# A change to a kernel

A Trainium2 kernel in raw Bass. Each change is traced through the code before it is run; then its result is given, and at the end why.

## The inputs

From the reference program:

~~~python
kernel_name = 'mk_vit_tower_d1_tok_img256_r4_bb9d0c'
~~~

The reference program's inputs, by name, type and shape:

~~~text
x: float32 [32, 64, 75, 3]
L0_tok_A: float32 [75, 75]
L0_tok_W0: float32 [3, 128]
L0_tok_b0: float32 [128]
L0_tok_g0: float32 [128]
L0_tok_be0: float32 [128]
L0_tok_m0: float32 [128]
L0_tok_v0: float32 [128]
L0_tok_W1: float32 [128, 128]
L0_tok_b1: float32 [128]
L0_tok_g1: float32 [128]
L0_tok_be1: float32 [128]
L0_tok_m1: float32 [128]
L0_tok_v1: float32 [128]
L0_tok_W2: float32 [128, 64]
L0_tok_b2: float32 [64]
L0_tok_g2: float32 [64]
L0_tok_be2: float32 [64]
L0_tok_m2: float32 [64]
L0_tok_v2: float32 [64]
L0_attn_ln1_w: float32 [64]
L0_attn_ln1_b: float32 [64]
L0_attn_in_proj_w: float32 [128, 64]
L0_attn_conv_w: float32 [64, 1, 3]
L0_attn_conv_b: float32 [64]
L0_attn_ssm_B: float32 [64, 8]
L0_attn_ssm_C: float32 [64, 8]
L0_attn_ssm_D: float32 [64]
L0_attn_out_proj_w: float32 [64, 64]
L0_attn_ln2_w: float32 [64]
L0_attn_ln2_b: float32 [64]
L0_attn_fc1_w: float32 [256, 64]
L0_attn_fc1_b: float32 [256]
L0_attn_fc2_w: float32 [64, 256]
L0_attn_fc2_b: float32 [64]
L0_ffn_ln1_w: float32 [64]
L0_ffn_ln2_w: float32 [64]
L0_ffn_wq: float32 [64, 64]
L0_ffn_wk: float32 [32, 64]
L0_ffn_wv: float32 [32, 64]
L0_ffn_wo: float32 [64, 64]
L0_ffn_router_w: float32 [8, 64]
L0_ffn_w1: float32 [8, 170, 64]
L0_ffn_w2: float32 [8, 64, 170]
L0_ffn_w3: float32 [8, 170, 64]
~~~

## The kernel

This version passes the check below. Parts that the changes do not touch are left out, as marked.

~~~python
from contextlib import ExitStack
import numpy as np
import concourse.bass as bass
from concourse import mybir
F32 = mybir.dt.float32
F32R = mybir.dt.float32r
ALU = mybir.AluOpType
ACT = mybir.ActivationFunctionType
AX = mybir.AxisListType
P = 128
SEQS, T, V, CIN, C1, C = 32, 64, 75, 3, 128, 64
FRAMES = SEQS * T
TILES = FRAMES // P
PAIRS = TILES // 2
SF = 8
STEPS = P // SF
NSTEP = FRAMES // SF
HALF = SF // 2 * V
PARTS = 4
GROUP = 32
BATCH = 4
NBATCH = STEPS // BATCH
# ... lines 23 to 30 stand in the diff
def offsets(parts):
    at, out = 0, {}
    for name, n in parts:
        out[name] = (at, n)
        at += n
# ... lines 36 to 49 stand in the diff
def program(nc, x, gcn, tail, moe, out):
    ctx = ExitStack()
    with ctx:
        def sb(name, shape, dt=F32):
            return ctx.enter_context(nc.sbuf_tensor(name, shape, dt))
        def sem(name):
            return ctx.enter_context(nc.semaphore(name))
        gcn_sb = sb("gcn_sb", [P, GCN_AT["xt0"][0]])
        tail_sb = sb("tail_sb", [P, TAIL_N])
        moe_sb = sb("moe_sb", [P, MOE_N])
        def g(name, rows=P):
            at, n = GCN_AT[name]
            return gcn_sb[0:rows, at:at + n]
        def w(name, r0=0, r1=P):
            at, n = TAIL_AT[name]
            return tail_sb[r0:r1, at:at + n]
        def m(name, rows=P):
# ... lines 67 to 97 stand in the diff
        x_new = sb("x_new", [P, TILES, C])
        n_tok = sb("n_tok", [P, TILES, C])
        d_tok = sb("d_tok", [P, TILES, C])
        y_tok = sb("y_tok", [P, TILES, C])
# ... lines 102 to 108 stand in the diff
        xc_tok = sb("xc_tok", [P, PAIRS, P])
        bc = sb("bc", [P, 8])
        bcs = sb("bcs", [P, 1])
# ... lines 112 to 115 left out
        v_tok = sb("v_tok", [P, TILES, NKV * HD])
        sm, pr, pt = (b[:].rearrange("p b (h s) -> p b h s", h=NH) for b in (buf_s, buf_p, buf_t))
        mx = sb("mx", [P, TILES * NH])
# ... lines 119 to 129 stand in the diff
        oh2 = sb("oh2", [P, TILES, NE])
        tmp8 = sb("tmp8", [P, TILES, NE])
        gate = sb("gate", [P, TILES, NE])
        r_a = sb("r_a", [P, TILES])
# ... lines 134 to 141 stand in the diff
        xt0_loaded = sem("xt0_loaded")
        x_loaded, x_taken = sem("x_loaded"), sem("x_taken")
# ... lines 144 to 161 stand in the diff
        xc_turned, xc_tok_ready, cum_summed, yz_ready, mix_summed, x2_ready, hx_ready = (
            sem("xc_turned"), sem("xc_tok_ready"), sem("cum_summed"), sem("yz_ready"),
            sem("mix_summed"), sem("x2_ready"), sem("hx_ready"))
        hb_ready = sem("hb_ready")
        fc1_summed, gelu_ready, fc2_summed = sem("fc1_summed"), sem("gelu_ready"), sem("fc2_summed")
        q_summed, q_ready, k_summed, k_ready, v_summed, v_ready = (
            sem("q_summed"), sem("q_ready"), sem("k_summed"), sem("k_ready"), sem("v_summed"),
            sem("v_ready"))
        kf_summed, kb_ready, s_summed, s_masked, max_ready, exp_ready, pt_turned, pt_ready = (
            sem("kf_summed"), sem("kb_ready"), sem("s_summed"), sem("s_masked"), sem("max_ready"),
            sem("exp_ready"), sem("pt_turned"), sem("pt_ready"))
        pv_summed, y_ready, y_turned, y_ch, wo_summed, x4_ready = (
            sem("pv_summed"), sem("y_ready"), sem("y_turned"), sem("y_ch"), sem("wo_summed"),
            sem("x4_ready"))
        f_turned, f_high, f_ready, wh_ready, wl_ready = (
            sem("f_turned"), sem("f_high"), sem("f_ready"), sem("wh_ready"), sem("wl_ready"))
        lg_summed, lg_ready, lexp_ready, gate_ready = (
            sem("lg_summed"), sem("lg_ready"), sem("lexp_ready"), sem("gate_ready"))
        e1_summed, e3_summed, silu_ready, hh_ready, eo_summed, eo_weighted, out_ready, stored = (
            sem("e1_summed"), sem("e3_summed"), sem("silu_ready"), sem("hh_ready"),
            sem("eo_summed"), sem("eo_weighted"), sem("out_ready"), sem("stored"))
        dve_chain = sem("dve_chain")
        h1_ps = ps[0:V, 0:2, :]
        g_ps = ps[:, 2:4, 0:HALF]
        h2_ps = ps[:, 4:6, 0:HALF]
        xt_ps = ps[0:V, 6, 0:CIN * P]
        gx_ps = ps[0:PARTS * GROUP, 7, 0:BATCH * V]
        def banks(a, n):
            return ps[:, a:a + n, :].rearrange("p b n -> p (b n)")
# ... lines 191 to 203 stand in the diff
            for j in range(1, TILES):
                sp.wait_ge(x_taken, j)
                sp.dma_start(x_tile[:], x[j * P:(j + 1) * P, :]).then_inc(x_loaded, 16)
            sp.wait_ge(out_ready, 1)
            sp.dma_start(out.rearrange("(j p) c -> p j c", p=P), y_tok[:]).then_inc(stored, 16)
            sp.wait_ge(stored, 16)
        @block.tensor
        def _(pe):
            def turn_x(j):
                pe.wait_ge(x_loaded, 16 * (j + 1))
# ... lines 214 to 225 stand in the diff
                for v in range(2):
                    mm = pe.matmul(h1_ps[:, v, :], gx[:, slot, :], w0_r[:, v, :], start=True, stop=True)
                mm.then_inc(h1_summed, 1)
            def mix(par):
                for f in range(SF):
# ... lines 231 to 252 stand in the diff
            layer0(1)
            def tile(i, last):
                at = i * STEPS
                for s in range(STEPS):
# ... lines 257 to 280 stand in the diff
            pe.wait_ge(h2w_free, 2 + NSTEP)
            pe.wait_ge(h1_ready, NSTEP)
            for j in range(TILES):
                mm = pe.matmul(banks(0, 2)[:, j * C:(j + 1) * C], sums[:, j * P:(j + 1) * P], g("w2"),
                               start=True, stop=True)
            mm.then_inc(h_summed, 1)
            def turn_pairs(src, dst, done):
                for p in range(PAIRS):
# ... lines 289 to 295 stand in the diff
            pe.wait_ge(norm_ch, 1)
            for bank, wn in ((4, "bd_xc"), (6, "bd_z")):
                for v in range(2):
                    mm = pe.matmul(ps[:, bank + v, :], w(wn), n_ch[:, v * 512:(v + 1) * 512],
# ... lines 300 to 302 left out
            for p in range(PAIRS):
                mm = pe.transpose(banks(2, 2)[:, p * P:(p + 1) * P], xc_ch[:, p * P:(p + 1) * P], ident)
# ... lines 305 to 315 left out
            pe.wait_ge(norm_ready, 2)
            turn_pairs(n_tok, banks(4, 2), norm_turned)
            pe.wait_ge(norm_ch, 2)
# ... lines 319 to 332 left out
            pe.wait_ge(norm_ready, 3)
            turn_pairs(n_tok, banks(0, 2), norm_turned)
            pe.wait_ge(norm_ch, 3)
            for par in range(2):
                rows = slice(par * C, (par + 1) * C)
# ... lines 338 to 354 left out
            def fold_keys(n):
                par, v = n % 2, n // 2
# ... lines 357 to 360 left out
            def scores(n, k):
                a = 4 * n + k
                par, v = n % 2, n // 2
# ... lines 364 to 402 left out
            pe.wait_ge(norm_ready, 4)
            for n in range(NCHUNK):
                for k in range(CHUNK):
                    j = CHUNK * n + k
                    mm = pe.transpose(ps[:, n, k * P:(k + 1) * P],
# ... lines 408 to 410 left out
            for j in range(TILES):
                mm = pe.matmul(ps[:, 4, j * NE:(j + 1) * NE], f_r[:, j * P:(j + 1) * P].bitcast(F32),
                               w("router"), start=True, stop=True)
            mm.then_inc(lg_summed, 1)
            pe.wait_ge(wl_ready, 2)
# ... lines 416 to 439 stand in the diff
                    up(n, b)
                pe.wait_ge(hh_ready, NHB * (n + 1))
                for k in range(CHUNK):
# ... lines 443 to 457 stand in the diff
                               h1_ps.rearrange("v b n -> v (b n)"), ACT.Relu).then_inc(h1_ready, 1)
            def h2_relu(k, par):
# ... lines 460 to 474 stand in the diff
                at = i * STEPS
# ... lines 476 to 485 stand in the diff
                tile(i, False)
            tile(TILES - 1, True)
            def norm_scale(n, src, scale, bias=None):
                act.wait_ge(norm_turned, n)
                if bias is None:
# ... lines 491 to 497 stand in the diff
            act.activation(xc_pad[:, :, 2:T + 2], banks(4, 2).rearrange("p (q t) -> p q t", t=T),
                           ACT.Copy).then_inc(xc_copied, 1)
            act.wait_ge(xz_summed, 2)
            act.activation(z_ch, banks(6, 2), ACT.Silu).then_inc(z_silu, 1)
            act.wait_ge(conv_ready, 1)
            act.activation(xc_ch, cv_ch, ACT.Silu).then_inc(xc_silu, 1)
# ... lines 504 to 514 stand in the diff
            def key_blocks(n):
                act.wait_ge(kf_summed, n + 1)
                if n >= 2:
                    act.wait_ge(s_summed, 4 * (n - 1))
                for h in range(NH):
                    a = act.activation(kb[:, n % 2, :, h, :], split(ps[:, 7, :], 4), ACT.Copy,
                                       scale=w("head")[:, h:h + 1])
                a.then_inc(kb_ready, 1)
            key_blocks(0)
            for a in range(TILES + 1):
                if a % 4 == 0 and a // 4 + 1 < TILES // 4:
                    key_blocks(a // 4 + 1)
                if a < TILES:
# ... lines 528 to 530 left out
                    for h in range(NH):
                        e = act.activation(pr[:, a % 2, h, :], sm[:, a % 2, h, :], ACT.Exp,
                                           bias=nmx[:, a * NH + h:a * NH + h + 1], scale=HD ** -0.5,
                                           accum_out=den[:, a * NH + h:a * NH + h + 1])
                    e.then_inc(exp_ready, 1)
                if a >= 1:
                    act.wait_ge(pt_turned, a)
                    if a >= 3:
                        act.wait_ge(pv_summed, a - 2)
                    act.activation(pt[:, (a - 1) % 2, :, :].rearrange("p h s -> p (h s)"),
# ... lines 541 to 549 stand in the diff
                               scale=w("rms2_w")).then_inc(f_high, 1)
            act.wait_ge(lg_ready, 2)
            act.activation(ep[:], lg[:], ACT.Exp).then_inc(lexp_ready, 1)
            for k in range(NCHUNK * NHB):
# ... lines 554 to 570 stand in the diff
                    pool.wait_ge(h2_ready, k + 1)
                    pool.wait_ge(h2w_free, k + 1)
# ... lines 573 to 584 stand in the diff
            def link(ins):
                chain[0] += 1
                ins.then_inc(dve_chain, 1)
# ... lines 588 to 607 stand in the diff
                dve.tensor_tensor(w0_exp[:, v, :].rearrange("p (f c) -> p f c", c=C1),
# ... lines 609 to 671 stand in the diff
                link(dve.tensor_tensor(d_tok[:], src, bcast(row_a[:], C), ALU.add))
                return rsqrt_scale(d_tok[:], dst, 1e-5)
            link(layer_norm(h_tok[:], x_tok[:]))
            layer_norm(x_tok[:], n_tok[:]).then_inc(norm_ready, 1)
            dve.wait_ge(tail_loaded, 16)
            link(dve.tensor_tensor(bc[:], w("ssm_b"), w("ssm_c"), ALU.mult))
            link(dve.tensor_reduce(bcs[:], bc[:], AX.X, ALU.add))
            link(dve.tensor_tensor(h_tok[:], h_tok[:], row(w("fc2_b")), ALU.add))
# ... lines 680 to 686 left out
            dve.scalar_tensor_tensor(out=seq(cv_ch), in0=xc_pad[:, :, 0:T], scalar=cw[:, 0:1],
                                     in1=seq(cw_ch), op0=ALU.mult, op1=ALU.add).then_inc(conv_ready, 1)
# ... lines 689 to 694 left out
            dve.tensor_tensor(cw_ch, cv_ch, z_ch, ALU.mult).then_inc(yz_ready, 1)
# ... lines 696 to 698 left out
            layer_norm(x_new[:], n_tok[:]).then_inc(norm_ready, 1)
            link(dve.tensor_tensor(h_tok[:], h_tok[:], x_new[:], ALU.add))
            dve.wait_ge(fc2_summed, 1)
            dve.tensor_tensor(flat(h_new), flat(h_tok), banks(6, 2), ALU.add).then_inc(hx_ready, 2)
            dve.wait_ge(hx_ready, 2)
            link(layer_norm(h_new[:], x_tok[:]))
            rsqrt_scale(x_tok[:], n_tok[:], 1e-6).then_inc(norm_ready, 1)
            rope = w("rope").rearrange("p (a t) -> p a t", a=1).to_broadcast([P, PAIRS, P])
            tok = lambda ap: ap.rearrange("p (a t) -> p a t", t=P)
            for par in range(2):
                dve.wait_ge(q_summed, par + 1)
                dve.tensor_tensor(tok(qq[:, par, :]), tok(banks(2, 2)), rope, ALU.mult).then_inc(q_ready, 1)
                dve.wait_ge(k_summed, par + 1)
                dve.tensor_tensor(tok(kk[:, par, :]), tok(banks(4, 2)), rope, ALU.mult).then_inc(k_ready, 1)
            causal = w("causal").rearrange("p (a s) -> p a s", a=1).to_broadcast([P, NH, P])
            for a in range(TILES):
# ... lines 715 to 717 left out
                dve.tensor_tensor(sm[:, a % 2, :, :], split(ps[:, 2 + a % 2, :], NH), causal,
                                  ALU.add).then_inc(s_masked, 1)
                dve.wait_ge(s_masked, a + 1)
                cols = slice(a * NH, (a + 1) * NH)
                link(dve.tensor_reduce(mx[:, cols], sm[:, a % 2, :, :], AX.X, ALU.max))
                dve.tensor_scalar(nmx[:, cols], mx[:, cols], -HD ** -0.5, None, ALU.mult).then_inc(max_ready, 1)
# ... lines 724 to 727 left out
            for par in range(2):
                for v in range(2):
                    o = y_tok[:, 8 * v + par:8 * v + 8:2, :].rearrange("p k (h d) -> p k h d", h=NH)
                    i = banks(0, 2).rearrange("p (j h d) -> p j h d", j=TILES, h=NH)[:, 8 * v + par:8 * v + 8:2, :, :]
                    r = order[:, v, par, :, :].rearrange("p k (h o) -> p k h o", o=1).to_broadcast([P, 4, NH, HD])
                    last = dve.tensor_tensor(o, i, r, ALU.mult)
            last.then_inc(y_ready, 1)
            dve.wait_ge(wo_summed, 1)
            link(dve.tensor_tensor(flat(x_new), flat(x_tok), banks(4, 2), ALU.add))
# ... lines 737 to 745 stand in the diff
                dve.scalar_tensor_tensor(out=f_r[C:, cols], in0=ps[C:, n, :], scalar=w("rms2_w", C, P),
                                         in1=f_r[C:, cols].bitcast(F32), op0=ALU.mult,
                                         op1=ALU.subtract).then_inc(f_ready, 1)
            dve.wait_ge(lg_summed, 1)
            dve.tensor_copy(lg[:].rearrange("p j e -> p (j e)"), ps[:, 4, 0:TILES * NE]).then_inc(lg_ready, 1)
            dve.wait_ge(lg_ready, 1)
            link(dve.tensor_reduce(r_a[:], lg[:], AX.X, ALU.max))
            dve.tensor_tensor(lg[:], lg[:], bcast(r_a[:], NE), ALU.subtract).then_inc(lg_ready, 1)
# ... lines 754 to 757 left out
            expert = w("expert").rearrange("p (j e) -> p j e", e=NE)
# ... lines 759 to 775 left out
            def weigh(a):
                dve.wait_ge(eo_summed, a + 1)
                dve.tensor_tensor(eo[:, a % 2, :, :], ps[:, 4 + a % 2, :].rearrange("p (e c) -> p e c", c=C),
                                  bcast(gate[:, a, :], C), ALU.mult).then_inc(eo_weighted, 1)
                dve.wait_ge(eo_weighted, a + 1)
                link(dve.tensor_reduce(n_tok[:, a, :], eo[:, a % 2, :, :].rearrange("p e c -> p c e"),
                                       AX.X, ALU.add))
            dve.wait_ge(f_turned, NCHUNK)
            for n in range(NCHUNK):
                for b in range(NHB):
                    k = n * NHB + b
                    dve.wait_ge(silu_ready, k + 1)
# ... lines 788 to 794 stand in the diff
            dve.tensor_tensor(y_tok[:], x_new[:], n_tok[:], ALU.add).then_inc(out_ready, 1)
def layout(inputs):
    f = {k: np.asarray(v) for k, v in inputs.items()}
    tok = lambda n: f["L0_tok_" + n]
    at = lambda n: f["L0_attn_" + n]
    fn = lambda n: f["L0_ffn_" + n]
    bn = lambda i, rows: np.concatenate([np.broadcast_to(tok(f"{n}{i}"), (rows, tok(f"{n}{i}").shape[0]))
                                         for n in ("g", "v", "b", "m", "be")], axis=1)
    def pack(parts, where, width):
        out = np.zeros((P, width), np.float32)
        for name, a in parts.items():
            o, n = where[name]
            out[:a.shape[0], o:o + n] = a.reshape(a.shape[0], n)
        return out
# ... lines 809 to 816 stand in the diff
        "bn0": bn(0, PARTS * GROUP), "bn2": bn(2, P),
        "bn1": np.stack([tok(f"{n}1") for n in ("g", "v", "b", "m", "be")], axis=1),
        "bias_row": (rows == CIN * SF).astype(np.float32)[:, None],
        "own_frame": ((rows[:, None] % SF == np.arange(SF)[None, :])
                      | (rows[:, None] == CIN * SF)).astype(np.float32),
        "xt0": xt0, "ident": np.eye(P, dtype=np.float32),
        "mean_v": np.full((V, P), 1.0 / V, np.float32),
# ... lines 824 to 829 left out
    def twice(a):
        a = a.reshape(C, -1)
        return np.concatenate([a, a])
# ... lines 833 to 843 left out
    same = s // T == t // T
    eye = np.eye(C, dtype=np.float32)
    tail = pack({
# ... lines 847 to 854 left out
        "ln1_w": twice(at("ln1_w")), "ln1_b": twice(at("ln1_b")), "conv_w": twice(at("conv_w")),
        "conv_b": twice(at("conv_b")), "ssm_b": twice(at("ssm_B")), "ssm_c": twice(at("ssm_C")),
        "ssm_d": twice(at("ssm_D")), "ln2_w": twice(at("ln2_w")), "ln2_b": twice(at("ln2_b")),
        "fc1_b": np.concatenate([at("fc1_b").reshape(FFB, C).T] * 2),
        "rms1_w": twice(fn("ln1_w")), "rms2_w": twice(fn("ln2_w")),
        "tri": (same & (s <= t)).astype(np.float32),
        "causal": np.where(same & (t <= s), 0.0, MASKED).astype(np.float32),
        "rope": rope, "fold": np.block([[eye, eye], [eye, eye]]).astype(np.float32),
# ... lines 863 to 872 stand in the diff
    import concourse.bacc as bacc
    from concourse.bass_utils import run_bass_kernel_spmd
# ... lines 875 to 877 left out
    out = nc.dram_tensor("out", (FRAMES, C), F32, kind="ExternalOutput").ap()
# ... lines 879 to 881 left out
~~~

## The check

Each version is built for the chip and then run in the instruction-level simulator with its race detector on. The run must end, and the outputs must be finite and agree with the reference within bounds. A version can fail by a data race, a semaphore race, a deadlock, NaN or inf, wrong values, a read of memory that it has not written, or a refusal by the build. The simulator fills memory that was never written with NaN and refuses most reads of bytes that still belong to an earlier tile. The race detector takes semaphore waits and drains, with what follows from them, as order. Queue order serves between TensorE's matmuls and transposes, except in the row-tile case below; on another engine it does not order a compute instruction's write after an earlier compute instruction's read, whatever the distance. It also counts as data races, when nothing orders them, two engines on one PSUM bank and 32-partition quadrant, reads included; two matmuls from different row tiles of one tiling mode into one bank and quadrant; and two Pool instructions in which different Q7 cores both read or both write the same 16 partitions, the cores being counted from each operand's start partition. A wait on an engine's compute instruction covers its earlier compute instructions. Most reads of SBUF or PSUM bytes last written under another tensor's name are refused, padding included.

## Change 1, to the kernel above

~~~diff
--- before.py
+++ after.py
@@ -23,8 +23,8 @@
 FFB = 4
 NH, HD, NKV, NE = 4, 16, 2, 8
 HID = int(8 / 3 * C)
-HB = HID // 2
-NHB = 2 * NE
+NHID = NE * HID
+NHB = -(-NHID // P)
 MASKED = -1e30
 CHUNK = 4
 NCHUNK = TILES // CHUNK
@@ -36,14 +36,17 @@
     return out, at
 GCN_PARTS = [("at", V), ("a", V), ("w1", C1), ("w2", C), ("w0", C1), ("bn0", 5 * C1), ("bn1", 5),
              ("bn2", 5 * C), ("bias_row", 1), ("own_frame", SF), ("ident", P),
-             ("mean_v", P), ("xt0", STEPS * PARTS * GROUP)]
+             ("mean_v", P), ("xt0", STEPS * GROUP)]
 TAIL_PARTS = [("bd_xc", P), ("bd_z", P), ("bd_out", P), ("bd_fc1", FFB * P), ("bd_fc2", FFB * P),
               ("bd_wo", P), ("wq", P), ("wk", P), ("wv", 2 * NKV * HD), ("router", NE),
               ("fc2_b", C), ("ln1_w", 1), ("ln1_b", 1), ("conv_w", 3), ("conv_b", 1), ("ssm_b", 8),
               ("ssm_c", 8), ("ssm_d", 1), ("ln2_w", 1), ("ln2_b", 1), ("fc1_b", FFB), ("rms1_w", 1),
               ("rms2_w", 1), ("tri", P), ("causal", P), ("rope", P), ("fold", P),
               ("head", NH), ("expert", TILES * NE)]
-MOE_PARTS = [("w1", NHB * HB), ("w3", NHB * HB), ("w2", NHB * C)]
+MOE_PARTS = [("w1", NHID), ("w3", NHID), ("w2", NHB * 2 * C)]
+def block_of_hidden(b):
+    first, last = b * P, min((b + 1) * P, NHID) - 1
+    return last - first + 1, first // HID, last // HID - first // HID + 1
 GCN_AT, GCN_N = offsets(GCN_PARTS)
 TAIL_AT, TAIL_N = offsets(TAIL_PARTS)
 MOE_AT, MOE_N = offsets(MOE_PARTS)
@@ -67,31 +70,32 @@
             at, n = MOE_AT[name]
             return moe_sb[0:rows, at:at + n]
         x_tile = sb("x_tile", [P, V * CIN])
-        xt = sb("xt", [V + 1, STEPS, PARTS * GROUP])
+        xt = sb("xt", [V + 1, BATCH, NBATCH, GROUP])
         gx = sb("gx", [PARTS * GROUP, STEPS, V], F32R)
         buf_s = sb("buf_s", [P, 2, NH * P])
         buf_p = sb("buf_p", [P, 2, NH * P])
         buf_t = sb("buf_t", [P, 2, NH * P])
         buf_ch = sb("buf_ch", [P, 4, PAIRS * P])
         buf_ff = sb("buf_ff", [P, FFB, PAIRS * P])
-        buf_1 = sb("buf_1", [P, NHB * CHUNK * P])
+        buf_r = sb("buf_r", [P, 8 * HALF], F32R)
+        buf_1 = sb("buf_1", [P, 2 * SF * C1 + 8 * HALF + FRAMES])
         w0_exp = buf_s[0:PARTS * GROUP, :, :]
         w0_r = sb("w0_r", [PARTS * GROUP, 2, 512], F32R)
         at = 2 * SF * C1
         h1 = buf_1[0:V, 0:at].rearrange("v (b f c) -> v b f c", b=2, f=SF)
-        gt, h2, h2w = (buf_1[:, at + n * 4 * HALF:at + (n + 1) * 4 * HALF].rearrange("p (b n) -> p b n", b=2)
-                       for n in range(3))
-        sums = buf_1[:, at + 12 * HALF:at + 12 * HALF + FRAMES]
+        h2, h2w = (buf_1[:, at + n * 4 * HALF:at + (n + 1) * 4 * HALF].rearrange("p (b n) -> p b n", b=2)
+                   for n in range(2))
+        sums = buf_1[:, at + 8 * HALF:at + 8 * HALF + FRAMES]
+        gh, gl = (buf_r[:, n * 4 * HALF:(n + 1) * 4 * HALF].rearrange("p (b n) -> p b n", b=2) for n in range(2))
+        w1g_h = sb("w1g_h", [P, C1], F32R)
+        w1g_l = sb("w1g_l", [P, C1], F32R)
         mean_a = sb("mean_a", [P, V])
-        half = sb("half", [P, C1])
-        s0 = sb("s0", [PARTS * GROUP, C1])
         c0 = sb("c0", [PARTS * GROUP, C1])
         w0s = sb("w0s", [PARTS * GROUP, C1])
-        s1 = sb("s1", [P, 1])
         c1 = sb("c1", [P, 1])
-        s2 = sb("s2", [P, C])
         c2 = sb("c2", [P, C])
         bn_e = sb("bn_e", [P, C1 + 1 + C])
+        bn_t = sb("bn_t", [P, 2, C1 + 1 + C])
         h_tok = sb("h_tok", [P, TILES, C])
         h_new = sb("h_new", [P, TILES, C])
         x_tok = sb("x_tok", [P, TILES, C])
@@ -102,7 +106,7 @@
         q_tok = y_tok
         row_a = sb("row_a", [P, TILES])
         row_v = sb("row_v", [P, TILES])
-        row_r = sb("row_r", [P, TILES])
+        row_t = sb("row_t", [P, 2, TILES])
         n_ch = sb("n_ch", [P, PAIRS * P])
         xc_pad = sb("xc_pad", [P, SEQS // 2, T + 2])
         xc_ch, cv_ch, cw_ch, z_ch = (buf_ch[:, n, :] for n in range(4))
@@ -119,11 +123,11 @@
         nmx = sb("nmx", [P, TILES * NH])
         den = sb("den", [P, TILES * NH])
         rden = sb("rden", [P, TILES * NH])
-        f_r = sb("f_r", [P, TILES * P], F32R)
-        w1_h = sb("w1_h", [P, NHB * HB], F32R)
-        w3_h = sb("w3_h", [P, NHB * HB], F32R)
-        w1_l = sb("w1_l", [P, NHB * HB], F32R)
-        w3_l = sb("w3_l", [P, NHB * HB], F32R)
+        f_r = buf_r[:, 0:TILES * P]
+        w1_h = sb("w1_h", [P, NHID], F32R)
+        w3_h = sb("w3_h", [P, NHID], F32R)
+        w1_l = sb("w1_l", [P, NHID], F32R)
+        w3_l = sb("w3_l", [P, NHID], F32R)
         lg = sb("lg", [P, TILES, NE])
         ep = sb("ep", [P, TILES, NE])
         oh1 = sb("oh1", [P, TILES, NE])
@@ -134,8 +138,8 @@
         r_b = sb("r_b", [P, TILES])
         r_c = sb("r_c", [P, TILES])
         r_d = sb("r_d", [P, TILES])
-        act_h = buf_p[0:HB, :, :]
-        hh = buf_1[0:HB, :].rearrange("p (b n) -> p b n", b=NHB)
+        act_h = buf_p
+        hh = buf_1[:, 0:NHB * CHUNK * P].rearrange("p (b n) -> p b n", b=NHB)
         eo = buf_t[:].rearrange("p b (e c) -> p b e c", e=NE)
         ps = ctx.enter_context(nc.psum_tensor("ps", [P, 8, 512], F32))
         gcn_loaded, tail_loaded, moe_loaded = sem("gcn_loaded"), sem("tail_loaded"), sem("moe_loaded")
@@ -144,18 +148,16 @@
         xt_ready = sem("xt_ready")
         gx_summed, gx_high, gx_ready = sem("gx_summed"), sem("gx_high"), sem("gx_ready")
         mean_summed, mean_ready = sem("mean_summed"), sem("mean_ready")
-        bn_eps, bn_rsqrt, c0_ready, w0_ready, w0_high, bn1_ready, bn2_ready = (
-            sem("bn_eps"), sem("bn_rsqrt"), sem("c0_ready"), sem("w0_ready"), sem("w0_high"),
-            sem("bn1_ready"), sem("bn2_ready"))
-        w0_low = sem("w0_low")
+        inverse_ready, guess_ready = sem("inverse_ready"), sem("guess_ready")
+        w0_ready, w0_high, w0_low, w1g_high, bn1_ready = (
+            sem("w0_ready"), sem("w0_high"), sem("w0_low"), sem("w1g_high"), sem("bn1_ready"))
+        g_high = sem("g_high")
         h1_summed, h1_ready = sem("h1_summed"), sem("h1_ready")
         g_summed, g_ready = sem("g_summed"), sem("g_ready")
         h2_summed, h2_ready = sem("h2_summed"), sem("h2_ready")
         h2_free, h2w_free, h2w_ready = sem("h2_free"), sem("h2w_free"), sem("h2w_ready")
         h_summed = sem("h_summed")
-        var_ready, rsqrt_ready, norm_ready, norm_turned, norm_ch = (
-            sem("var_ready"), sem("rsqrt_ready"), sem("norm_ready"), sem("norm_turned"), sem("norm_ch"))
-        pow_ready = sem("pow_ready")
+        norm_ready, norm_turned, norm_ch = sem("norm_ready"), sem("norm_turned"), sem("norm_ch")
         pad_zero, xz_summed, xc_copied, conv_ready, xc_silu, z_silu = (
             sem("pad_zero"), sem("xz_summed"), sem("xc_copied"), sem("conv_ready"), sem("xc_silu"),
             sem("z_silu"))
@@ -191,13 +193,13 @@
         def split(ap, a):
             return ap.rearrange("p (a b) -> p a b", a=a)
         ident = g("ident")
-        GX_STEPS = [6, 9, 12, 14]
+        GX_STEPS = [5, 7, 10, 13]
         block = ctx.enter_context(nc.Block())
         @block.sync
         def _(sp):
             sp.dma_start(gcn_sb[:], gcn[:, 0:GCN_AT["xt0"][0]]).then_inc(gcn_loaded, 16)
             at, n = GCN_AT["xt0"]
-            sp.dma_start(xt[:].rearrange("v s g -> v (s g)"), gcn[0:V + 1, at:at + n]).then_inc(xt0_loaded, 16)
+            sp.dma_start(xt[:].rearrange("v b q g -> v (b q g)"), gcn[0:V + 1, at:at + n]).then_inc(xt0_loaded, 16)
             sp.dma_start(x_tile[:], x[0:P, :]).then_inc(x_loaded, 16)
             sp.dma_start(tail_sb[:], tail).then_inc(tail_loaded, 16)
             sp.dma_start(moe_sb[:], moe).then_inc(moe_loaded, 16)
@@ -214,12 +216,10 @@
                 for i in range(CIN):
                     mm = pe.transpose(xt_ps[:, i * P:(i + 1) * P], x_tile[:, i::CIN], ident)
                 mm.then_inc(x_taken, 1)
-            def gx_batch(j, b):
-                pe.wait_ge(xt_ready, PARTS * (j + 1))
-                for k in range(BATCH):
-                    slot = BATCH * b + k
-                    mm = pe.matmul(gx_ps[:, k * V:(k + 1) * V],
-                                   xt[:, slot, :],
+            def gx_sums(j):
+                pe.wait_ge(xt_ready, j + 1)
+                for b in range(BATCH):
+                    mm = pe.matmul(gx_ps[:, b * V:(b + 1) * V], xt[:, b, :, :].rearrange("v q g -> v (q g)"),
                                    g("at", V + 1), start=True, stop=True)
                 mm.then_inc(gx_summed, 1)
             def layer0(slot):
@@ -231,22 +231,22 @@
                     v, k = divmod(f, SF // 2)
                     mm = pe.matmul(g_ps[:, v, k * V:(k + 1) * V], h1[:, par, f, :], g("at", V),
                                    start=True, stop=True)
-                mm.then_inc(g_summed, 1)
+                    if k == SF // 2 - 1:
+                        mm.then_inc(g_summed, 1)
             def layer1(par):
                 for v in range(2):
-                    mm = pe.matmul(h2_ps[:, v, :], g("w1"), gt[:, par, v * HALF:(v + 1) * HALF],
-                                   start=True, stop=True)
+                    cols = slice(v * HALF, (v + 1) * HALF)
+                    pe.matmul(h2_ps[:, v, :], w1g_h[:], gh[:, par, cols], start=True, stop=False)
+                    pe.matmul(h2_ps[:, v, :], w1g_h[:], gl[:, par, cols], start=False, stop=False)
+                    mm = pe.matmul(h2_ps[:, v, :], w1g_l[:], gh[:, par, cols], start=False, stop=True)
                 mm.then_inc(h2_summed, 1)
             pe.wait_ge(gcn_loaded, 16)
             pe.matmul(ps[:, 0, 0:V], g("mean_v", V), g("a", V), start=True, stop=True).then_inc(mean_summed, 1)
             turn_x(0)
-            for b in range(NBATCH):
-                if b:
-                    pe.wait_ge(gx_ready, b)
-                gx_batch(0, b)
-            pe.wait_ge(w0_low, 2)
+            gx_sums(0)
+            pe.wait_ge(w0_low, 4)
             pe.wait_ge(mean_ready, 1)
-            pe.wait_ge(gx_ready, NBATCH)
+            pe.wait_ge(gx_ready, 3)
             layer0(0)
             pe.wait_ge(h1_ready, 1)
             mix(0)
@@ -257,24 +257,22 @@
                     if not (last and s + 2 >= STEPS):
                         pe.wait_ge(h1_ready, at + s + 2)
                         if (s + 2) % BATCH == 0:
-                            pe.wait_ge(gx_ready, i * NBATCH + (s + 2) // BATCH + 1)
+                            pe.wait_ge(gx_ready, 3 * (i * NBATCH + (s + 2) // BATCH + 1))
                         layer0((s + 2) % STEPS)
                     if not (last and s + 1 >= STEPS):
                         if last and s + 2 >= STEPS:
                             pe.wait_ge(h1_ready, at + s + 2)
-                        pe.wait_ge(g_ready, at + s + 1)
+                        pe.wait_ge(g_ready, 2 * (at + s + 1))
                         mix((s + 1) % 2)
                     if last and s + 1 >= STEPS:
-                        pe.wait_ge(g_ready, at + s + 1)
+                        pe.wait_ge(g_ready, 2 * (at + s + 1))
                     pe.wait_ge(h2_ready, at + s)
                     layer1(s % 2)
                     if not last:
                         if s == 1:
                             turn_x(i + 1)
-                        if s in GX_STEPS:
-                            b = GX_STEPS.index(s)
-                            pe.wait_ge(gx_ready, (i + 1) * NBATCH + b)
-                            gx_batch(i + 1, b)
+                        if s == 3:
+                            gx_sums(i + 1)
             with pe.Fori(0, TILES - 1) as i:
                 tile(i, False)
             tile(TILES - 1, True)
@@ -289,7 +287,7 @@
                     mm = pe.transpose(dst[:, p * P:(p + 1) * P], src[:, 2 * p:2 * p + 2, :], ident)
                 mm.then_inc(done, 1)
             pe.wait_ge(tail_loaded, 16)
-            pe.wait_ge(g_ready, NSTEP)
+            pe.wait_ge(g_ready, 2 * NSTEP)
             pe.wait_ge(h2_ready, NSTEP)
             pe.wait_ge(norm_ready, 1)
             turn_pairs(n_tok, banks(2, 2), norm_turned)
@@ -416,24 +414,25 @@
             pe.wait_ge(lg_ready, 1)
             def up(n, b):
                 k = NHB * n + b
-                cols = slice(b * HB, (b + 1) * HB)
+                rows = block_of_hidden(b)[0]
+                cols = slice(b * P, b * P + rows)
                 f = f_r[:, n * CHUNK * P:(n + 1) * CHUNK * P]
                 for bank, hi, lo, done, free in ((0, w1_h, w1_l, e1_summed, silu_ready),
                                                  (2, w3_h, w3_l, e3_summed, hh_ready)):
                     if k >= 2:
                         pe.wait_ge(free, k - 1)
-                    o = ps[0:HB, bank + k % 2, :]
+                    o = ps[0:rows, bank + k % 2, :]
                     pe.matmul(o, hi[:, cols], f, start=True, stop=False)
                     pe.matmul(o, lo[:, cols], f, start=False, stop=True).then_inc(done, 1)
             def down(n, k):
                 a = CHUNK * n + k
                 if a >= 2:
                     pe.wait_ge(eo_weighted, a - 1)
-                for e in range(NE):
-                    for q in range(2):
-                        b = 2 * e + q
-                        mm = pe.matmul(ps[:, 4 + a % 2, e * C:(e + 1) * C], hh[:, b, k * P:(k + 1) * P],
-                                       m("w2", HB)[:, b * C:(b + 1) * C], start=(q == 0), stop=(q == 1))
+                for b in range(NHB):
+                    rows, e, ne = block_of_hidden(b)
+                    mm = pe.matmul(ps[:, 4 + a % 2, e * C:(e + ne) * C], hh[0:rows, b, k * P:(k + 1) * P],
+                                   m("w2", rows)[:, b * 2 * C:(b * 2 + ne) * C], start=(b == 0),
+                                   stop=(b == NHB - 1), skip_group_check=True)
                 mm.then_inc(eo_summed, 1)
             for n in range(NCHUNK):
                 for b in range(NHB):
@@ -443,15 +442,22 @@
                     down(n, k)
         @block.scalar
         def _(act):
-            def xt_copy(j, part):
+            def xt_copy(j):
                 act.wait_ge(x_taken, j + 1)
-                act.activation(xt[0:V, :, part * GROUP:part * GROUP + CIN * SF].rearrange("v s (i f) -> v s i f", f=SF),
-                               xt_ps.rearrange("v (i s f) -> v s i f", i=CIN, f=SF),
-                               ACT.Copy).then_inc(xt_ready, 1)
-            def gx_copy(j, b):
-                act.wait_ge(gx_summed, j * NBATCH + b + 1)
-                act.activation(gx[:, BATCH * b:BATCH * (b + 1), :],
-                               gx_ps.rearrange("p (s v) -> p s v", v=V), ACT.Copy).then_inc(gx_high, 1)
+                for i in range(CIN):
+                    a = act.activation(xt[0:V, :, :, i * SF:(i + 1) * SF].rearrange("v b q f -> v q b f"),
+                                       xt_ps[:, i * P:(i + 1) * P].rearrange("v (q b f) -> v q b f", q=NBATCH, f=SF),
+                                       ACT.Copy)
+                a.then_inc(xt_ready, 1)
+            def gx_copy(j, q):
+                act.wait_ge(gx_summed, j + 1)
+                act.activation(gx[0:GROUP, BATCH * q:BATCH * (q + 1), :],
+                               gx_ps[q * GROUP:(q + 1) * GROUP, :].rearrange("p (s v) -> p s v", v=V),
+                               ACT.Copy).then_inc(gx_high, 1)
+            def g_copy(k, par):
+                for v in range(2):
+                    act.wait_ge(g_summed, 2 * k + v + 1)
+                    act.activation(gh[:, par, v * HALF:(v + 1) * HALF], g_ps[:, v, :], ACT.Copy).then_inc(g_high, 1)
             def h1_relu(k, par):
                 act.wait_ge(h1_summed, k + 1)
                 act.activation(h1[:, par, :, :].rearrange("v f c -> v (f c)"),
@@ -460,15 +466,23 @@
                 act.wait_ge(h2_summed, k + 1)
                 act.wait_ge(h2_free, k + 1)
                 act.activation(split(h2[:, par, :], 2), h2_ps, ACT.Relu, bias=c1[:, 0:1],
-                               scale=s1[:, 0:1]).then_inc(h2_ready, 1)
+                               scale=bn_t[:, 1, C1:C1 + 1]).then_inc(h2_ready, 1)
+            guesses = [0]
+            def rsqrt_guess(t):
+                guesses[0] += 1
+                act.wait_ge(inverse_ready, guesses[0])
+                act.activation(t, t, ACT.Sqrt).then_inc(guess_ready, 1)
+            act.wait_ge(gcn_loaded, 16)
+            act.activation(w1g_h[:], g("w1"), ACT.Copy).then_inc(w1g_high, 1)
+            rsqrt_guess(bn_t[:, 0, :])
+            act.wait_ge(xt0_loaded, 16)
+            xt_copy(0)
+            for q in range(NBATCH):
+                gx_copy(0, q)
             act.wait_ge(w0_ready, 2)
             act.activation(w0_r[:], w0_exp, ACT.Copy).then_inc(w0_high, 1)
-            act.wait_ge(xt0_loaded, 16)
-            for part in range(PARTS):
-                xt_copy(0, part)
-            for b in range(NBATCH):
-                gx_copy(0, b)
             h1_relu(0, 0)
+            g_copy(0, 0)
             h1_relu(1, 1)
             act.wait_ge(bn1_ready, 1)
             def tile(i, last):
@@ -476,10 +490,12 @@
                 for s in range(STEPS):
                     if not (last and s + 2 >= STEPS):
                         h1_relu(at + s + 2, s % 2)
+                    if not (last and s + 1 >= STEPS):
+                        g_copy(at + s + 1, (s + 1) % 2)
                     h2_relu(at + s, s % 2)
                     if not last:
-                        if 1 <= s <= PARTS:
-                            xt_copy(i + 1, s - 1)
+                        if s == 1:
+                            xt_copy(i + 1)
                         if s in GX_STEPS:
                             gx_copy(i + 1, GX_STEPS.index(s))
             with act.Fori(0, TILES - 1) as i:
@@ -491,7 +507,12 @@
                     act.activation(n_ch[:], src, ACT.Copy, scale=scale).then_inc(norm_ch, 1)
                 else:
                     act.activation(n_ch[:], src, ACT.Identity, bias=bias, scale=scale).then_inc(norm_ch, 1)
+            act.wait_ge(moe_loaded, 16)
+            act.activation(w1_h[:], m("w1"), ACT.Copy).then_inc(wh_ready, 1)
+            act.activation(w3_h[:], m("w3"), ACT.Copy).then_inc(wh_ready, 1)
             act.wait_ge(tail_loaded, 16)
+            rsqrt_guess(row_t[:, 0, :])
+            rsqrt_guess(row_t[:, 0, :])
             norm_scale(1, banks(2, 2), w("ln1_w"), w("ln1_b"))
             act.wait_ge(xz_summed, 1)
             act.wait_ge(pad_zero, 1)
@@ -504,11 +525,14 @@
             act.wait_ge(xc_turned, 1)
             act.activation(xc_tok[:].rearrange("p a b -> p (a b)"), banks(2, 2),
                            ACT.Copy).then_inc(xc_tok_ready, 1)
+            rsqrt_guess(row_t[:, 0, :])
             norm_scale(2, banks(4, 2), w("ln2_w"), w("ln2_b"))
             for fb in range(FFB):
                 act.wait_ge(fc1_summed, fb + 1)
                 act.activation(ff[:, fb, :], banks(2 * (fb % 2), 2), ACT.Gelu,
                                bias=w("fc1_b")[:, fb:fb + 1]).then_inc(gelu_ready, 1)
+            rsqrt_guess(row_t[:, 0, :])
+            rsqrt_guess(row_t[:, 0, :])
             norm_scale(3, banks(0, 2), w("rms1_w"))
             act.wait_ge(v_summed, 1)
             act.activation(v_tok[:].rearrange("p a b -> p (a b)"), ps[:, 6, :], ACT.Copy).then_inc(v_ready, 1)
@@ -541,9 +565,7 @@
                                    ps[:, 4 + (a - 1) % 2, :], ACT.Copy).then_inc(pt_ready, 1)
             act.wait_ge(y_turned, 1)
             act.activation(n_ch[:], banks(2, 2), ACT.Copy).then_inc(y_ch, 1)
-            act.wait_ge(moe_loaded, 16)
-            act.activation(w1_h[:], m("w1"), ACT.Copy).then_inc(wh_ready, 1)
-            act.activation(w3_h[:], m("w3"), ACT.Copy).then_inc(wh_ready, 1)
+            rsqrt_guess(row_t[:, 0, :])
             for n in range(NCHUNK):
                 act.wait_ge(f_turned, n + 1)
                 act.activation(f_r[:, n * CHUNK * P:(n + 1) * CHUNK * P], ps[:, n, :], ACT.Copy,
@@ -554,17 +576,11 @@
                 act.wait_ge(e1_summed, k + 1)
                 if k >= 2:
                     act.wait_ge(hh_ready, k - 1)
-                act.activation(act_h[:, k % 2, :], ps[0:HB, k % 2, :], ACT.Silu).then_inc(silu_ready, 1)
+                rows = block_of_hidden(k % NHB)[0]
+                act.activation(act_h[0:rows, k % 2, :], ps[0:rows, k % 2, :], ACT.Silu).then_inc(silu_ready, 1)
         @block.gpsimd
         def _(pool):
             pool.memset(xc_pad[:, :, 0:2], 0.0).then_inc(pad_zero, 1)
-            pool.memset(half[:], -0.5).then_inc(pow_ready, 1)
-            pool.wait_ge(pow_ready, 1)
-            pool.wait_ge(bn_eps, 3)
-            pool.tensor_tensor(s0[:], bn_e[0:PARTS * GROUP, 0:C1], half[0:PARTS * GROUP, :], ALU.pow).then_inc(bn_rsqrt, 1)
-            pool.tensor_tensor(s1[:], bn_e[:, C1:C1 + 1], half[:, 0:1], ALU.pow).then_inc(bn_rsqrt, 1)
-            pool.tensor_tensor(s2[:], bn_e[:, C1 + 1:], half[:, 0:C], ALU.pow).then_inc(bn_rsqrt, 1)
-            pool.wait_ge(mean_ready, 1)
             def tile(i):
                 for s in range(STEPS):
                     k = i * STEPS + s
@@ -573,12 +589,13 @@
                     pool.tensor_tensor(split(h2w[:, s % 2, :], SF), split(h2[:, s % 2, :], SF),
                                        mean_a[:].rearrange("p (a v) -> p a v", a=1).to_broadcast([P, SF, V]),
                                        ALU.mult).then_inc(h2_free, 1)
+            pool.wait_ge(mean_ready, 1)
             pool.nop().then_inc(h2_free, 2)
             with pool.Fori(0, TILES) as i:
                 tile(i)
-            for n in range(6):
-                pool.wait_ge(var_ready, n + 1)
-                pool.tensor_tensor(row_r[:], row_v[:], half[:, 0:TILES], ALU.pow).then_inc(rsqrt_ready, 1)
+            for n, (hi, lo, name) in enumerate(((w1_h, w1_l, "w1"), (w3_h, w3_l, "w3"))):
+                pool.wait_ge(wh_ready, n + 1)
+                pool.tensor_tensor(lo[:], m(name), hi[:].bitcast(F32), ALU.subtract).then_inc(wl_ready, 1)
         @block.vector
         def _(dve):
             chain = [0]
@@ -588,20 +605,42 @@
                 dve.wait_ge(dve_chain, chain[0])
             def bcast(ap, n):
                 return ap.rearrange("p (a o) -> p a o", o=1).to_broadcast([ap.shape[0], ap.shape[1], n])
+            def gx_parts(n, q):
+                steps = slice(BATCH * q, BATCH * (q + 1))
+                high = gx[0:GROUP, steps, :].bitcast(F32)
+                dve.wait_ge(gx_high, n)
+                dve.tensor_copy(gx[GROUP:2 * GROUP, steps, :], high).then_inc(gx_ready, 1)
+                for part in (2, 3):
+                    dve.tensor_tensor(gx[part * GROUP:(part + 1) * GROUP, steps, :],
+                                      gx_ps[q * GROUP:(q + 1) * GROUP, :].rearrange("p (s v) -> p s v", v=V),
+                                      high, ALU.subtract).then_inc(gx_ready, 1)
             dve.wait_ge(gcn_loaded, 16)
             G0 = PARTS * GROUP
             bn0, bn1, bn2 = g("bn0", G0), g("bn1"), g("bn2")
-            dve.tensor_scalar(bn_e[0:G0, 0:C1], bn0[:, C1:2 * C1], 1e-5, None, ALU.add).then_inc(bn_eps, 1)
-            dve.tensor_scalar(bn_e[:, C1:C1 + 1], bn1[:, 1:2], 1e-5, None, ALU.add).then_inc(bn_eps, 1)
-            dve.tensor_scalar(bn_e[:, C1 + 1:], bn2[:, C:2 * C], 1e-5, None, ALU.add).then_inc(bn_eps, 1)
+            dve.tensor_scalar(bn_e[0:G0, 0:C1], bn0[:, C1:2 * C1], 1e-5, None, ALU.add)
+            dve.tensor_scalar(bn_e[:, C1:C1 + 1], bn1[:, 1:2], 1e-5, None, ALU.add)
+            link(dve.tensor_scalar(bn_e[:, C1 + 1:], bn2[:, C:2 * C], 1e-5, None, ALU.add))
+            guesses = [0]
+            def rsqrt(e, t, n=1):
+                guesses[0] += 1
+                dve.reciprocal(t[:, 0, :], e).then_inc(inverse_ready, 1)
+                dve.wait_ge(guess_ready, guesses[0])
+                link(dve.tensor_tensor(t[:, 1, :], t[:, 0, :], t[:, 0, :], ALU.mult))
+                link(dve.scalar_tensor_tensor(out=t[:, 1, :], in0=t[:, 1, :], scalar=-0.5, in1=e,
+                                              op0=ALU.mult, op1=ALU.mult))
+                link(dve.scalar_tensor_tensor(out=t[:, 1, :], in0=t[:, 1, :], scalar=1.5, in1=t[:, 0, :],
+                                              op0=ALU.add, op1=ALU.mult))
+            rsqrt(bn_e[:], bn_t)
+            s0, s1, s2 = bn_t[0:G0, 1, 0:C1], bn_t[:, 1, C1:C1 + 1], bn_t[:, 1, C1 + 1:]
             def bn_shift(s, c, bn, n):
                 link(dve.tensor_tensor(s, s, bn[:, 0:n], ALU.mult))
                 link(dve.tensor_tensor(c, bn[:, 2 * n:3 * n], bn[:, 3 * n:4 * n], ALU.subtract))
                 link(dve.tensor_tensor(c, c, s, ALU.mult))
                 return dve.tensor_tensor(c, c, bn[:, 4 * n:5 * n], ALU.add)
-            dve.wait_ge(bn_rsqrt, 3)
-            link(bn_shift(s0[:], c0[:], bn0, C1))
-            link(dve.tensor_tensor(w0s[:], g("w0", G0), s0[:], ALU.mult))
+            for q in range(NBATCH):
+                gx_parts(q + 1, q)
+            link(bn_shift(s0, c0[:], bn0, C1))
+            link(dve.tensor_tensor(w0s[:], g("w0", G0), s0, ALU.mult))
             link(dve.scalar_tensor_tensor(out=w0s[:], in0=c0[:], scalar=g("bias_row", G0), in1=w0s[:],
                                           op0=ALU.mult, op1=ALU.add))
             for v in range(2):
@@ -609,63 +648,58 @@
                                   w0s[:].rearrange("p (a c) -> p a c", a=1).to_broadcast([G0, SF // 2, C1]),
                                   bcast(g("own_frame", G0)[:, v * SF // 2:(v + 1) * SF // 2], C1),
                                   ALU.mult).then_inc(w0_ready, 1)
-            bn_shift(s1[:], c1[:], bn1, 1).then_inc(bn1_ready, 1)
-            link(bn_shift(s2[:], c2[:], bn2, C))
+            bn_shift(s1, c1[:], bn1, 1).then_inc(bn1_ready, 1)
+            link(bn_shift(s2, c2[:], bn2, C))
             dve.wait_ge(w0_high, 1)
             dve.wait_ge(w0_ready, 2)
             for part in (1, 3):
                 rows = slice(part * GROUP, (part + 1) * GROUP)
                 dve.tensor_tensor(w0_r[rows, :, :], w0_exp[rows, :, :], w0_r[rows, :, :].bitcast(F32),
                                   ALU.subtract).then_inc(w0_low, 1)
+            dve.wait_ge(w1g_high, 1)
+            dve.tensor_tensor(w1g_l[:], g("w1"), w1g_h[:].bitcast(F32), ALU.subtract).then_inc(w0_low, 2)
             dve.wait_ge(mean_summed, 1)
             dve.tensor_copy(mean_a[:], ps[:, 0, 0:V]).then_inc(mean_ready, 1)
             dve.nop().then_inc(h2w_free, 2)
-            def gx_low(n, b):
-                rows = slice(2 * GROUP, PARTS * GROUP)
-                o = gx[rows, BATCH * b:BATCH * (b + 1), :]
-                dve.wait_ge(gx_high, n)
-                dve.tensor_tensor(o, gx_ps[rows, :].rearrange("p (s v) -> p s v", v=V), o.bitcast(F32),
-                                  ALU.subtract).then_inc(gx_ready, 1)
-            def g_copy(k, par):
-                dve.wait_ge(g_summed, k + 1)
-                dve.tensor_copy(split(gt[:, par, :], 2), g_ps).then_inc(g_ready, 1)
+            def g_low_part(k, par):
+                for v in range(2):
+                    cols = slice(v * HALF, (v + 1) * HALF)
+                    dve.wait_ge(g_high, 2 * k + v + 1)
+                    dve.tensor_tensor(gl[:, par, cols], g_ps[:, v, :], gh[:, par, cols].bitcast(F32),
+                                      ALU.subtract).then_inc(g_ready, 1)
             def vertex_sum(k, par, col):
                 dve.wait_ge(h2_free, k + 3)
                 dve.tensor_reduce(sums[:, col], split(h2w[:, par, :], SF), AX.X, ALU.add).then_inc(h2w_free, 1)
-            for b in range(NBATCH):
-                gx_low(b + 1, b)
             for k in range(3):
-                g_copy(k, k % 2)
+                g_low_part(k, k % 2)
             def tile(i, last):
                 at = i * STEPS
                 for s in range(STEPS):
                     col = slice(i * P + s * SF, i * P + s * SF + SF) if last else bass.ds(i * P + s * SF, SF)
                     vertex_sum(at + s, s % 2, col)
                     if not (last and s + 3 >= STEPS):
-                        g_copy(at + s + 3, (s + 3) % 2)
+                        g_low_part(at + s + 3, (s + 3) % 2)
                     if not last and s + 2 in GX_STEPS:
-                        b = GX_STEPS.index(s + 2)
-                        gx_low((i + 1) * NBATCH + b + 1, b)
+                        q = GX_STEPS.index(s + 2)
+                        gx_parts((i + 1) * NBATCH + q + 1, q)
             with dve.Fori(0, TILES - 1) as i:
                 tile(i, False)
             tile(TILES - 1, True)
             dve.wait_ge(h_summed, 1)
             h2d = h_tok[:]
             row = lambda ap: ap.rearrange("p (a c) -> p a c", a=1).to_broadcast([P, TILES, C])
-            link(dve.tensor_tensor(h2d, banks(0, 2).rearrange("p (j c) -> p j c", c=C), row(s2[:]), ALU.mult))
+            link(dve.tensor_tensor(h2d, banks(0, 2).rearrange("p (j c) -> p j c", c=C), row(s2), ALU.mult))
             link(dve.tensor_tensor(h2d, h2d, row(c2[:]), ALU.add))
-            norms = [0]
             def rsqrt_scale(src, dst, eps, twice=False):
                 link(dve.tensor_tensor(q_tok[:], src, src, ALU.mult))
                 link(dve.tensor_reduce(row_v[:], q_tok[:], AX.X, ALU.add))
-                norms[0] += 1
-                dve.tensor_scalar(row_v[:], row_v[:], 1.0 / C, eps, ALU.mult, ALU.add).then_inc(var_ready, 1)
-                dve.wait_ge(rsqrt_ready, norms[0])
+                link(dve.tensor_scalar(row_v[:], row_v[:], 1.0 / C, eps, ALU.mult, ALU.add))
+                rsqrt(row_v[:], row_t)
                 if twice:
                     src = src.rearrange("p j (a c) -> p j a c", a=1).to_broadcast([P, TILES, 2, C])
-                    return dve.tensor_tensor(dst, src, row_r[:].rearrange("p (j a c) -> p j a c", a=1, c=1)
+                    return dve.tensor_tensor(dst, src, row_t[:, 1, :].rearrange("p (j a c) -> p j a c", a=1, c=1)
                                              .to_broadcast([P, TILES, 2, C]), ALU.mult)
-                return dve.tensor_tensor(dst, src, bcast(row_r[:], C), ALU.mult)
+                return dve.tensor_tensor(dst, src, bcast(row_t[:, 1, :], C), ALU.mult)
             def layer_norm(src, dst):
                 link(dve.tensor_reduce(row_a[:], src, AX.X, ALU.add))
                 link(dve.tensor_scalar(row_a[:], row_a[:], -1.0 / C, None, ALU.mult))
@@ -737,9 +771,6 @@
             rsqrt_scale(x_new[:], n_twice, 1e-6, twice=True).then_inc(norm_ready, 1)
             dve.wait_ge(norm_ready, 4)
             link(dve.tensor_tensor(x_new[:], x_new[:], h_new[:], ALU.add))
-            dve.wait_ge(wh_ready, 2)
-            for hi, lo, name in ((w1_h, w1_l, "w1"), (w3_h, w3_l, "w3")):
-                dve.tensor_tensor(lo[:], m(name), hi[:].bitcast(F32), ALU.subtract).then_inc(wl_ready, 1)
             for n in range(NCHUNK):
                 cols = slice(n * CHUNK * P, (n + 1) * CHUNK * P)
                 dve.wait_ge(f_high, n + 1)
@@ -788,7 +819,8 @@
                     dve.wait_ge(e3_summed, k + 1)
                     if n and b == 0:
                         dve.wait_ge(eo_summed, CHUNK * n)
-                    dve.tensor_tensor(hh[:, b, :], act_h[:, k % 2, :], ps[0:HB, 2 + k % 2, :],
+                    rows = block_of_hidden(b)[0]
+                    dve.tensor_tensor(hh[0:rows, b, :], act_h[0:rows, k % 2, :], ps[0:rows, 2 + k % 2, :],
                                       ALU.mult).then_inc(hh_ready, 1)
                 for k in range(CHUNK):
                     weigh(CHUNK * n + k)
@@ -809,8 +841,8 @@
     rows = np.arange(PARTS * GROUP) % GROUP
     w0 = np.zeros((PARTS, 4, SF, C1), np.float32)
     w0[:, :CIN] = np.broadcast_to(tok("W0")[None, :, None, :], (PARTS, CIN, SF, C1))
-    xt0 = np.zeros((V + 1, STEPS, PARTS, GROUP), np.float32)
-    xt0[V, :, :, CIN * SF] = 1.0
+    xt0 = np.zeros((V + 1, STEPS, GROUP), np.float32)
+    xt0[V, :, CIN * SF] = 1.0
     gcn = pack({
         "at": np.concatenate([tok("A").T, np.ones((1, V), np.float32)]),
         "a": tok("A"), "w1": tok("W1"), "w2": tok("W2"), "w0": w0.reshape(PARTS * GROUP, C1),
@@ -863,10 +895,16 @@
         "head": (np.arange(P)[:, None] % (NH * HD) // HD == np.arange(NH)[None, :]).astype(np.float32),
         "expert": np.broadcast_to(np.tile(np.arange(NE) - NE, TILES), (P, TILES * NE)).astype(np.float32),
     }, TAIL_AT, TAIL_N)
-    up = lambda a: twice(a.reshape(NHB * HB, C).T)
+    up = lambda a: twice(a.reshape(NHID, C).T)
+    w2 = np.zeros((P, NHB, 2, C), np.float32)
+    for b in range(NHB):
+        rows, e, _ = block_of_hidden(b)
+        for r in range(rows):
+            expert, k = divmod(b * P + r, HID)
+            w2[r, b, expert - e] = fn("w2")[expert, :, k]
     moe = pack({
         "w1": up(fn("w1")), "w3": up(fn("w3")),
-        "w2": fn("w2").reshape(NE, C, 2, HB).transpose(3, 0, 2, 1),
+        "w2": w2,
     }, MOE_AT, MOE_N)
     return {"x": f["x"].reshape(FRAMES, V * CIN), "gcn": gcn, "tail": tail, "moe": moe}
 def kernel(**inputs):
~~~

### Trace

1. The hunks in order.
 - Constants: HB becomes NHID = 8·170 = 1360 and NHB = 11; xt0 shrinks to 16·32 = 512 columns; MoE w2 becomes 11·128 columns; `block_of_hidden` is new.
 - Buffers: xt is [76,4,4,32]; buf_r holds gh and gl, later f_r; buf_1 shrinks to 6496; w1g_h, w1g_l, bn_t and row_t are new; half, s0, s1, s2 and row_r go.
 - Semaphores: inverse_ready, guess_ready, w1g_high and g_high are new; the pow set goes.
 - PE: `gx_sums` (bank 7), a per-half g_summed, a three-term layer1, and up/down over 11 blocks.
 - ACT: xt_copy, gx_copy per quadrant, g_copy, rsqrt_guess, and the w1_h/w3_h copies moved earlier.
 - Pool: pow removed, w1_l/w3_l added.
 - DVE: gx_parts, g_low_part, rsqrt.
 - Host: xt0 and w2 packing.

2. xt and gx layout. xt_copy writes `"v b q f -> v q b f"` from `"v (q b f) -> v q b f"`, so slot s = 4q+b lands at [b,q]. For each b the matmul has K = 76, M = 4·32 = 128, and output partition q·32+g. gx_copy moves quadrant q to gx[0:32, 4q:4q+4]. Could columns 25..31 of a group be unwritten? The xt0 DMA writes all 512 columns of 76 rows, and ACT waits xt0_loaded before its first copy. The ones sit at row 75, column 24 of every slot, so the [b,q] reorder leaves them unchanged. gx parts become high, high, low, low against w0_r high, low, high, low, which is the full product.

3. Bank 7. ACT reads quadrant q in gx_copy; DVE reads quadrant q only after `dve.wait_ge(gx_high, n)`. ACT on q+1 beside DVE on q uses different quadrants, and the Trainium skill's PSUM page says these may be accessed together. `gx_sums(i+1)` at s=3 rewrites all quadrants. Its nearest gx_ready wait (s=2) is 3(4i+2), covering only q=0 and 1 of tile i. Are q=2 and 3 still being read? At s=3 PE has also waited g_ready 2(at+4), which is g_low_part(at+3), issued at DVE step 0 of tile i. All gx_parts of tile i were in DVE steps 3, 5, 8 and 11 of tile i-1, and a wait on an engine's compute instruction covers its earlier compute instructions. For i=0 they precede g_low_part(0).

4. gx overwrite. gx_copy(i+1,q) runs at ACT steps 5, 7, 10 and 13, after h1_relu(at+s+2), which proves layer0 slots through 7, 9, 12 and 15 finished. The overwritten slots end at 3, 7, 11 and 15. DVE's parts follow gx_high and inherit the order. layer0 of slot 0 of the next tile, PE s=14, waits 3(4i+5), exactly q=0's three increments; slot 4, s=2, waits 3(4i+6).

5. xt and xt_ps. xt_copy(i+1) waits x_taken i+2; turn_x(i+1) follows gx_sums(i) on PE, so the xt reads are over. turn_x(i+1) rewrites bank 6 after gx_sums(i) waited xt_ready i+1. That increment is on the third copy and covers the first two.

6. g path. mix increments g_summed at f=3 and f=7, so 2k+1 frees bank 2 for ACT and 2k+2 frees bank 3. DVE reads a bank only after g_high for that half. mix(s+1) waits g_ready 2(at+s+1), which is both halves of g_low_part(at+s). gh/gl of k=at+s+3 reuse the parity of at+s+1; mix(at+s+3) runs at PE step s+2, after layer1(s+1). layer1(s) is behind the same g_ready wait.

7. Deadlock in the loop? DVE step 3 waits gx_high from ACT step 5. ACT step 5 needs PE layer0(7), mix(6) and layer1(5), and h2_free from Pool at+3, which needs vertex_sum(at+1). PE step 5 needs g_low_part(at+5), from DVE step 2. gx_sums sits at PE step 3, and needs xt_copy from ACT step 1. Everything DVE 3 needs is from earlier DVE work. DVE 11 with ACT 13 has the same offset and needs g_low_part(at+13) from DVE 10. The last tile skips new gx work. Totals: g_ready 512, matching `2 * NSTEP`.

8. Start. DVE sends inverse 1; ACT copies w1g_h, takes the square root, then xt_copy(0) waits x_taken 1 from PE, whose preceding work needs only loads. gx_copy 0..3 feed gx_parts; DVE then makes w0_exp, and ACT answers with w0_high. `pe.wait_ge(w0_low, 4)` sums 1+1+2. ACT's prologue h1_relu(0), g_copy(0), h1_relu(1) matches PE's layer0(0), mix(0), layer0(1). No cycle.

9. rsqrt. y = sqrt(1/e), then y·(1.5 − 0.5·e·y²): each step is linked, and the chain is right. bn_e has all 193 columns on 128 partitions, and the third link covers the first two adds. Calls: one BN, then two layer norms, x_new, h_new, x_tok, and the twice one: seven. ACT guesses: one, then two before norm_scale(1), one before (2), two before (3), one after y_ch: seven. Positions: guess 4 comes after xc_tok_ready; guesses 5 and 6 after all gelus, which fc2_summed needs; guess 7 after y_ch, which wo_summed needs. The later rewrite of row_t[:,1] follows many links that cover the unlinked final multiply, and ACT's in-place write waits inverse_ready.

10. Pool. With the pow waits gone, Pool waits mean_ready before the loop and wh_ready n+1 after it; ACT waited moe_loaded before wh_ready, so m(name) is loaded. Operands are SBUF and all start at partition 0, so each core keeps its own partitions. PE's `pe.wait_ge(wl_ready, 2)` now covers Pool rather than DVE, but lg_ready 1 from DVE comes after the DVE work the old wait covered.

11. Aliases. f_r uses 2048 of buf_r's 2400 columns under the same tensor name; ACT overwrites after f_turned, long after layer1. hh takes 11·512 = 5632 of buf_1's 6496; sums lie at 4448..6495 and were read before h_summed. Lines 112 to 115 are left out, so other views of buffers are not judged. Space falls: xt −6144 B, buf_1 −6784 B, buf_r against f_r +1408 B, MoE +1536 B, w1g +1024 B, bn_t +1544 B, less the removed tensors.

12. MoE blocks. b=0: 128 rows, e=0, ne=1. b=1: hidden 128..255, e=0, ne=2. b=5: 640..767, e=3, ne=2. b=10: 1280..1359, 80 rows, e=7, ne=1. ne never exceeds 2, so w2's two slots suffice, and host `w2[r, b, expert - e]` matches device columns from b·128 + (expert − e)·64. Does one start per bank spoil experts 1..7? start on b=0 clears the whole bank's bits on all quadrants (M=128). b=1 then adds to columns 0..63 and overwrites 64..127, and every later expert's first touch overwrites. Only the last block stops, and eo is read after that. `skip_group_check=True` addresses the group check.

13. Odd NHB. Parity uses k = 11n+b on PE, ACT and DVE alike, and ACT takes `k % NHB` for rows. At k=11 PE waits silu_ready 10 and hh_ready 10, both for k=9, the same parity. Rows read in act_h and hh equal rows written, 80 in b=10. The hh rewrite waits eo_summed 4n.

14. Operand rules. gx_parts has one PSUM and one SBUF input, in differing quadrants; the hazard in the Trainium skill's VectorE page needs two SBUF inputs. layer1's F32R operands were all written as F32R. g_copy and h2 use N = 300, within a bank.

15. No fault follows from the printed lines. The riskiest access is the bank 7 rewrite by gx_sums(i+1), closed by `pe.wait_ge(g_ready, 2 * (at + s + 1))`; next is the shared-bank accumulation, closed by the bit clear at b=0. Remaining doubt lies in left-out views and builder rules on Pool's F32R output. The forecast is a pass.

Verdict before the run: it passes the check (chance of passing: 83 in 100).

### Result

The version passed the check.

## Why change 1 passed

A near version failed with a data race:

~~~text
RaceCondition: Serialization hazard (Pool instruction with Q7 core 2 writing SBUF partitions 32-47 then Pool instruction with Q7 core 0 writing SBUF partitions 32-47): the earlier instruction is Pool instruction #5 and engine Pool is only synchronized with Pool instructions through #4 when the current instruction issues; two Q7 cores both reading, or both writing, the same 16 SBUF partitions at the same time can corrupt data and hang the Pool engine (seen on trn2 hardware). Make the Pool engine wait for the earlier instruction's completion before it issues the current one.
Earlier instruction:
[cut]
~~~

From that version to this one (the hunks that bear on the fault; 4 others are left out):

~~~diff
--- before.py
+++ after.py
@@ -247,5 +247,5 @@
             pe.wait_ge(w0_low, 4)
             pe.wait_ge(mean_ready, 1)
-            pe.wait_ge(gx_ready, 2)
+            pe.wait_ge(gx_ready, 3)
             layer0(0)
             pe.wait_ge(h1_ready, 1)
@@ -258,5 +258,5 @@
                         pe.wait_ge(h1_ready, at + s + 2)
                         if (s + 2) % BATCH == 0:
-                            pe.wait_ge(gx_ready, 2 * (i * NBATCH + (s + 2) // BATCH + 1))
+                            pe.wait_ge(gx_ready, 3 * (i * NBATCH + (s + 2) // BATCH + 1))
                         layer0((s + 2) % STEPS)
                     if not (last and s + 1 >= STEPS):
@@ -590,20 +590,8 @@
                                        mean_a[:].rearrange("p (a v) -> p a v", a=1).to_broadcast([P, SF, V]),
                                        ALU.mult).then_inc(h2_free, 1)
-                    if not last and s in GX_STEPS:
-                        q = GX_STEPS.index(s)
-                        repeat_gx((i + 1) * NBATCH + q + 1, q)
-            def repeat_gx(n, q):
-                steps = slice(BATCH * q, BATCH * (q + 1))
-                pool.wait_ge(gx_low, n)
-                for a in (0, 2):
-                    pool.tensor_copy(gx[(a + 1) * GROUP:(a + 2) * GROUP, steps, :],
-                                     gx[a * GROUP:(a + 1) * GROUP, steps, :].bitcast(F32)).then_inc(gx_ready, 1)
-            for q in range(NBATCH):
-                repeat_gx(q + 1, q)
             pool.wait_ge(mean_ready, 1)
             pool.nop().then_inc(h2_free, 2)
-            with pool.Fori(0, TILES - 1) as i:
-                tile(i, False)
-            tile(TILES - 1, True)
+            with pool.Fori(0, TILES) as i:
+                tile(i)
             for n, (hi, lo, name) in enumerate(((w1_h, w1_l, "w1"), (w3_h, w3_l, "w3"))):
                 pool.wait_ge(wh_ready, n + 1)
@@ -618,10 +606,13 @@
             def bcast(ap, n):
                 return ap.rearrange("p (a o) -> p a o", o=1).to_broadcast([ap.shape[0], ap.shape[1], n])
-            def gx_low_part(n, q):
+            def gx_parts(n, q):
                 steps = slice(BATCH * q, BATCH * (q + 1))
+                high = gx[0:GROUP, steps, :].bitcast(F32)
                 dve.wait_ge(gx_high, n)
-                dve.tensor_tensor(gx[2 * GROUP:3 * GROUP, steps, :],
-                                  gx_ps[q * GROUP:(q + 1) * GROUP, :].rearrange("p (s v) -> p s v", v=V),
-                                  gx[0:GROUP, steps, :].bitcast(F32), ALU.subtract).then_inc(gx_low, 1)
+                dve.tensor_copy(gx[GROUP:2 * GROUP, steps, :], high).then_inc(gx_ready, 1)
+                for part in (2, 3):
+                    dve.tensor_tensor(gx[part * GROUP:(part + 1) * GROUP, steps, :],
+                                      gx_ps[q * GROUP:(q + 1) * GROUP, :].rearrange("p (s v) -> p s v", v=V),
+                                      high, ALU.subtract).then_inc(gx_ready, 1)
             dve.wait_ge(gcn_loaded, 16)
             G0 = PARTS * GROUP
~~~

Building the four 32-partition parts of `gx` could most easily have broken the kernel. The near version made parts 1 and 3 on Pool: `pool.tensor_copy(gx[(a + 1) * GROUP:(a + 2) * GROUP, steps, :], ...)`, whose first output starts at partition 32.

The deciding rule is the check's own: cores are counted from each operand's start partition, and, as the message repeats, two Pool instructions may not have different cores write the same 16 partitions unordered. For an output starting at 32, core 0 writes partitions 32-47. For one starting at 0, core 2 does.

The printed part of the message names cores 2 and 0 but no code lines. The pair is likely `pool.memset(xc_pad[:, :, 0:2], 0.0)` and the first copy, since the memset is the only full-height Pool write before it. `pool.wait_ge(gx_low, n)` waits on DVE, not on that memset.

In this version the memset remains, and every printed Pool compute operand starts at partition 0, so each core keeps its own partitions. The copy became `dve.tensor_copy(gx[GROUP:2 * GROUP, steps, :], high)`, and part 3 a second DVE subtract. With three increments per quadrant, PE waits `gx_ready` 3 and multiples of 3.

The trace in hindsight. Step 10 decided it: Pool operands "all start at partition 0". Step 15 ranked the bank 7 rewrite as riskiest; that closes as step 3 says, while the near version broke on Pool.

Step 14 is false in "in differing quadrants": at q=0 `gx_ps[0:32]` and `high` both start at partition 0; only q=1 to 3 differ. Also, the first instruction of `gx_parts` is a copy with one SBUF input. Its conclusion stands, because no instruction there has two SBUF tensor inputs.

The pass settles step 15's doubt over Pool's F32R output for build and simulator; a chip was not run. Step 11 left views in the omitted lines unjudged, and the pass shows no simulator fault there.

To carry over. When small copies of partition slices move to or from Pool, compare each Pool operand's start partition with its unsynchronized Pool neighbours, a distant memset included, and recount the consumer's semaphore targets.
